# A change to a kernel

A Trainium2 kernel in raw Bass. Each change is traced through the code before it is run; then its result is given, and at the end why.

## The inputs

From the reference program:

~~~python
kernel_name = 'mk_prb_d4_jaxref_r4_b03d82'
~~~

The reference program's inputs, by name, type and shape:

~~~text
L0_attn_x: float32 [8, 512, 256]
L0_attn_time_decay: float32 [256]
L0_attn_time_first: float32 [256]
L0_attn_time_shift: float32 [1, 1, 256]
L0_attn_Wk: float32 [256, 256]
L0_attn_Wv: float32 [256, 256]
L0_attn_Wr: float32 [256, 256]
L0_attn_Wck: float32 [256, 1024]
L0_attn_Wcv: float32 [1024, 256]
L0_attn_Wcr: float32 [256, 256]
L0_attn_ln1_g: float32 [256]
L0_attn_ln1_b: float32 [256]
L0_attn_ln2_g: float32 [256]
L0_attn_ln2_b: float32 [256]
L0_ffn_input_ids: int32 [2, 128]
L0_ffn_gate_w: float32 [16, 256]
L0_ffn_gate_b: float32 [16]
L0_ffn_w13: float32 [16, 256, 256]
L0_ffn_w2: float32 [16, 256, 128]
L0_ffn_w13_s: float32 [256, 256]
L0_ffn_w2_s: float32 [256, 128]
L1_attn_Wq: float32 [256, 256]
L1_attn_Wk: float32 [256, 256]
L1_attn_Wv: float32 [256, 256]
L1_attn_Wo: float32 [256, 256]
L1_attn_gamma: float32 [16]
L1_attn_beta: float32 [16]
L1_ffn_weight: float32 [256, 256]
L1_ffn_alpha: float32 [1]
L1_ffn_bias: float32 [256]
L2_attn_W_qkvf: float32 [1024, 256]
L2_attn_W_conv: float32 [16, 16, 4]
L2_attn_W_proj: float32 [256, 256]
L2_attn_W_ff1: float32 [256, 1024]
L2_attn_W_ff2: float32 [1024, 256]
L2_attn_ln1_g: float32 [256]
L2_attn_ln1_b: float32 [256]
L2_attn_ln2_g: float32 [256]
L2_attn_ln2_b: float32 [256]
L2_ffn_router_w: float32 [8, 256]
L2_ffn_up_proj: float32 [8, 256, 512]
L2_ffn_down_proj: float32 [8, 256, 256]
L3_attn_W_qkv: float32 [256, 768]
L3_attn_b_qkv: float32 [768]
L3_attn_W_vconv: float32 [256, 3]
L3_ffn_gamma1: float32 [256]
L3_ffn_Wq: float32 [256, 256]
L3_ffn_bq: float32 [256]
L3_ffn_Wdown: float32 [256, 64]
L3_ffn_bdown: float32 [64]
L3_ffn_Wup: float32 [64, 512]
L3_ffn_bup: float32 [512]
L3_ffn_Wo: float32 [256, 256]
L3_ffn_bo: float32 [256]
L3_ffn_gamma2: float32 [256]
L3_ffn_Wg: float32 [256, 8]
L3_ffn_bg: float32 [8]
L3_ffn_We: float32 [8, 256, 256]
~~~

## The kernel

This version passes the check below. Parts that the changes do not touch are left out, as marked.

~~~python
from contextlib import ExitStack
import concourse.bass as bass
from concourse import mybir
F32 = mybir.dt.float32
ALU = mybir.AluOpType
ACT = mybir.ActivationFunctionType
AX = mybir.AxisListType
P = 128
B, T, D = 8, 512, 256
KD = D // P
TT = T // P
NT = B * TT
LN_EPS = 1e-5
ONE = 1
DMA = 16
class Room:
    def __init__(self, nc, stack, phase):
        self.nc, self.stack, self.phase = nc, stack, phase
        self.sems = []
        stack.callback(self.clear)
    def block(self):
        nc = self.nc
        for n, sem in enumerate(self.sems):
# ... lines 24 to 32 left out
    def sb(self, name, *shape):
        return self.stack.enter_context(self.nc.sbuf_tensor(f"{self.phase}_{name}", [P, *shape], F32))
    def ps(self, name, *shape):
        return self.stack.enter_context(self.nc.psum_tensor(f"{self.phase}_{name}", [P, *shape], F32))
    def sem(self, name):
        self.sems.append(self.stack.enter_context(self.nc.semaphore(f"{self.phase}_{name}")))
        return self.sems[-1]
# ... lines 40 to 46 left out
    def __init__(self, nc, room, name, keep, eps=None):
        self.nc, self.neg_half = nc, keep.neg_half
        self.eps = keep.eps if eps is None else eps
        self.always = keep.always
        self.stats = room.sb(f"{name}_stats", TT, 6)
        self.moments = room.sb(f"{name}_moments", TT, 2)
        self.var_eps = room.sb(f"{name}_var_eps", TT)
        self.rstd = room.sb(f"{name}_rstd", TT)
        self.stats_done = room.sem(f"{name}_stats_done")
        self.moments_done = room.sem(f"{name}_moments_done")
        self.eps_added = room.sem(f"{name}_eps_added")
        self.rstd_done = room.sem(f"{name}_rstd_done")
# ... lines 59 to 80 left out
    def __init__(self, room, name, banks):
        self.ps = room.ps(name, banks, T)
        self.is_filled = [room.sem(f"{name}_filled{n}") for n in range(banks)]
        self.is_freed = [room.sem(f"{name}_freed{n}") for n in range(banks)]
        self.place = {}
    def take(self, *work):
        use, n = divmod(len(self.place), len(self.is_filled))
        self.place[work] = n, use
# ... lines 89 to 105 left out
RATIO_MAX = 1e24
WAVES0 = ((0, 3), (3, B))
WAVE_TILES = tuple((end - first) * TT * TOP0 + EXPERTS0 - 1 for first, end in WAVES0)
LIST_AT = (0, -(-WAVE_TILES[0] // 4) * 4)
TILES0 = LIST_AT[1] + WAVE_TILES[1]
MOST_TILES = max(WAVE_TILES)
HIDE = -3e38
class Routing:
    def __init__(self, nc, room, keep, wave):
        self.nc, self.keep, self.wave = nc, keep, wave
        first, end = WAVES0[wave]
        self.tiles = slice(TT * first, TT * end)
        self.c = c = TT * (end - first)
        self.work = [room.sb(f"work{n}", c * EXPERTS0) for n in range(2)]
        self.picked = [room.sb(f"picked{n}", c, EXPERTS0) for n in range(TOP0)]
        self.either = room.sb("either", c, EXPERTS0)
        self.more = room.sb("more", EXPERTS0, c)
        self.best = room.sb("best", c)
        self.used = room.sb("used", 3, EXPERTS0)
        self.past = room.sb("past", -(-WAVE_TILES[wave] // 2), EXPERTS0)
        self.expert_of = room.sb("expert_of", MOST_TILES + 1)
        self.slot = room.sb("slot", TOP0, c)
        self.share = room.sb("share", TOP0, c)
        self.share_sum = room.sb("share_sum", c)
        self.step, self.counted = room.sem("route_step"), room.sem("counted")
        self.counts_read, self.slots_ready = room.sem("counts_read"), room.sem("slots_ready")
        self.experts_ready, self.weighed = room.sem("experts_ready"), room.sem("weighed")
        at = 0
        self.table = {}
        for name, size in (("rank", EXPERTS0), ("threshold", NT), ("tile", MOST_TILES),
                           ("again0", EXPERTS0 * TT * WAVES0[0][1]), ("again1", EXPERTS0 * TT * (B - WAVES0[1][0]))):
            self.table[name] = keep.counting[:, at:at + size]
            at += size
# ... lines 139 to 143 left out
        nc, step, c = self.nc, self.step, self.c
# ... lines 145 to 187 left out
    def vector_place(self, dve, between):
        nc, keep, step, c, used = self.nc, self.keep, self.step, self.c, self.used
        totals = self.work[0][:].rearrange("p (e t) -> p e t", e=EXPERTS0)
        over = self.work[1][:].rearrange("p (e t) -> p e t", e=EXPERTS0)
        place = self.work[1][:].rearrange("p (t e) -> p t e", e=EXPERTS0)
# ... lines 193 to 225 left out
        for n in range(TOP0):
            dve.wait_ge(step, ONE + 35 + 2 * n)
            nc.vector.tensor_tensor(self.either[:], self.picked[n][:], place, ALU.mult).then_inc(step, 1)
# ... lines 229 to 233 left out
        nc.vector.tensor_copy(keep.slot_int[:, :, self.tiles], self.slot[:]).then_inc(self.slots_ready, 1)
        between()
        half = -(-WAVE_TILES[self.wave] // 2)
        for n in range(2):
# ... lines 238 to 240 left out
            nc.vector.tensor_tensor(self.past[:, 0:m, :], self.by_expert(used[:, 1, :], m),
                                    self.table["tile"][:, half * n:half * n + m].rearrange("p (j a) -> p j a", a=1)
                                    .broadcast_to([P, m, EXPERTS0]), ALU.is_le).then_inc(step, 1)
# ... lines 244 to 249 left out
        end = WAVE_TILES[self.wave]
# ... lines 251 to 254 left out
        at = LIST_AT[self.wave]
        nc.vector.tensor_copy(keep.expert_int[:, at:at + end], self.expert_of[:, 0:end]).then_inc(self.experts_ready, 1)
        between()
    def vector_weigh(self, dve, between):
        nc, step, c = self.nc, self.weighed, self.c
        dve.wait_ge(self.step, ONE + 43)
        for n in range(TOP0):
# ... lines 262 to 267 left out
            nc.vector.tensor_reduce(self.share[:, n, :], self.either[:], AX.X, ALU.add).then_inc(step, 1)
            between()
        dve.wait_ge(step, ONE + 8)
        nc.vector.tensor_reduce(self.share_sum[:], self.share[:].rearrange("p n t -> p t n"), AX.X, ALU.add).then_inc(step, 1)
        between()
        dve.wait_ge(step, ONE + 9)
        nc.vector.reciprocal(self.share_sum[:], self.share_sum[:]).then_inc(step, 1)
        between()
        dve.wait_ge(step, ONE + 10)
        nc.vector.scalar_tensor_tensor(
            out=self.keep.gate0[:, :, self.tiles], in0=self.share[:], scalar=ROUTE_SCALE,
            in1=self.share_sum[:].rearrange("p (a t) -> p a t", a=1).broadcast_to([P, TOP0, c]),
# ... lines 280 to 285 stand in the diff
        room = Room(nc, stack, "p0")
        ident, x_res, rows, scan = keep.ident, keep.x_res, keep.rows0, keep.scan
        w_kvr = room.sb("w_kvr", KD, 3 * D)
        w_gate = room.sb("w_gate", KD, EXPERTS0)
        gate_b = room.sb("gate_b", EXPERTS0)
        w13s = room.sb("w13s", KD, 2 * INTER0)
        w2s = room.sb("w2s", D)
# ... lines 293 to 301 stand in the diff
        hidden = room.sb("hidden", T)
        ps_x = room.ps("ps_x", KD, T)
        ps_h = room.ps("ps_h", KD, T)
        ps_k = room.ps("ps_k", KD, T)
        ps_v = room.ps("ps_v", KD, T)
# ... lines 307 to 309 left out
        weights_in, cols_in, x_in = room.sem("weights_in"), room.sem("cols_in"), room.sem("x_in")
        xn_saved, v_saved, r_saved = room.sem("xn_saved"), room.sem("v_saved"), room.sem("r_saved")
        setup_done = room.sem("setup_done")
        xn_ready, hn_ready = room.sem("xn_ready"), room.sem("hn_ready")
        xn_turned, hn_turned = room.sem("xn_turned"), room.sem("hn_turned")
        xnT_ready, hT_ready = room.sem("xnT_ready"), room.sem("hT_ready")
        projected = room.sem("projected")
        k_out, v_out, r_out = room.sem("k_out"), room.sem("v_out"), room.sem("r_out")
        gated, scores_ready, biased_ready = room.sem("gated"), room.sem("scores_ready"), room.sem("biased_ready")
        tables_in = room.sem("tables_in")
# ... lines 320 to 328 stand in the diff
        def nothing():
# ... lines 330 to 337 stand in the diff
            for dst, src in ((w_kvr[:], io.l0_w_kvr),
                             (w_gate[:], io.l0_w_gate), (gate_b[:], io.l0_gate_b), (w13s[:], io.l0_w13s),
                             (w2s[:], io.l0_w2s)):
# ... lines 341 to 377 stand in the diff
                dve.wait_ge(scores_ready, ONE + i + 1)
                nc.vector.tensor_tensor(keep.biased[:, batch(i), :], keep.scores[:, batch(i), :],
                                        gate_b[:].rearrange("p (a e) -> p a e", a=1).broadcast_to([P, TT, EXPERTS0]),
# ... lines 381 to 394 stand in the diff
                    norms(i + 1)
# ... lines 396 to 398 left out
                if i == WAVE_END - 1:
                    dve.wait_ge(tables_in, ONE + 2 * DMA)
                    dve.wait_ge(setup_done, ONE + 5)
# ... lines 402 to 407 left out
        def _(pool):
            def scatter(first, last):
                for t in range(first, last):
                    for n in range(TOP0):
                        nc.gpsimd.indirect_dma_start(
                            io.sorted0_scratch, bass.IndirectOffsetOnAxis(ap=keep.slot_int[:, n, t:t + 1], axis=0),
                            rows[:, t, :], None).then_inc(keep.scattered0[0], DMA)
# ... lines 415 to 425 left out
        def _(act):
            act.wait_ge(keep.always, 1)
            def clear_list(n):
                first, last = (0, LIST_AT[1], TILES0)[n:n + 2]
                act.dma_start(io.sorted0_scratch[P * first:P * last].rearrange("(a p) d -> p a d", p=P),
                              keep.zero[:].rearrange("p (a d) -> p a d", a=1).broadcast_to([P, last - first, D])
                              ).then_inc(keep.zeroed0[n], DMA)
            act.wait_ge(cols_in, ONE + DMA)
            act.wait_ge(setup_done, ONE + 5)
# ... lines 435 to 442 stand in the diff
                act.wait_ge(up_done, ONE + i)
                nc.scalar.copy(xnT[:], ps_x[:]).then_inc(xnT_ready, 1)
# ... lines 445 to 456 stand in the diff
                                     ACT.Sigmoid).then_inc(scores_ready, 1)
                act.wait_ge(up_done, ONE + i + 1)
                act.wait_ge(hidden_ready, ONE + i)
# ... lines 460 to 469 stand in the diff
            for i in range(1, B):
# ... lines 471 to 477 left out
        def _(pe):
            pe.wait_ge(weights_in, ONE + 5 * DMA)
            pe.wait_ge(setup_done, ONE + 5)
            def turn_rows(i):
                pe.wait_ge(xn_ready, ONE + i + 1)
# ... lines 483 to 485 left out
                for k in range(KD):
                    for t in range(TT):
                        last = nc.tensor.transpose(ps_x[:, k, t * P:(t + 1) * P], rows[:, TT * i + t, k * P:(k + 1) * P], ident[:])
                last.then_inc(xn_turned, 1)
                pe.wait_ge(hn_ready, ONE + i + 1)
                pe.wait_ge(r_out, ONE + i)
                for k in range(KD):
                    for t in range(TT):
                        last = nc.tensor.transpose(ps_h[:, k, t * P:(t + 1) * P], hn[:, t, k * P:(k + 1) * P], ident[:])
                last.then_inc(hn_turned, 1)
            def products(i):
                pe.wait_ge(hT_ready, ONE + i + 1)
                pe.wait_ge(silu_ready, ONE + i)
                pe.wait_ge(hidden_ready, ONE + i)
                for n, ps in enumerate((ps_k, ps_v, ps_h)):
                    if n == 1:
# ... lines 502 to 509 stand in the diff
                    for k in range(KD):
# ... lines 511 to 513 left out
                pe.wait_ge(k_out, ONE + i + 1)
                for m in range(2):
                    for k in range(KD):
                        last = nc.tensor.matmul(ps_k[:, m, :], w13s[:, k, m * INTER0:(m + 1) * INTER0], xnT[:, k, :],
                                                start=(k == 0), stop=(k == KD - 1))
                last.then_inc(up_done, 1)
            def shared_down(i):
                pe.wait_ge(hidden_ready, ONE + i + 1)
                pe.wait_ge(v_out, ONE + i + 1)
# ... lines 523 to 535 left out
                    routing.tensor_count(pe, totals, upto)
            shared_down(B - 1)
# ... lines 538 to 544 stand in the diff
    with ExitStack() as stack:
        room = Room(nc, stack, "p1")
        ident, scan = keep.ident, keep.scan
        w_expert = room.sb("w_expert", EXPERTS0, 2 * 2 * INTER0 + D)
        sorted_in = [room.sb(f"sorted_in{n}", PER_LOAD0, D) for n in range(2)]
        sortedT = [room.sb(f"sortedT{n}", KD, P) for n in range(2)]
        silu_g = [room.sb(f"silu_g{n}", INTER0) for n in range(2)]
# ... lines 552 to 559 stand in the diff
        expert_in = room.sem("expert_in")
# ... lines 561 to 567 stand in the diff
        @block.tensor
        def _(pe):
# ... lines 570 to 612 left out
        def _(sp):
# ... lines 614 to 616 left out
            for g in range(LOADS0 + 2):
# ... lines 618 to 626 left out
                if g >= 2:
                    done = tiles0_of(g - 2)
                    sp.wait_ge(*side.when_freed("down", done[-1]))
                    at, n = P * done[0], len(done)
# ... lines 631 to 635 left out
        def _(pool):
            pool.wait_ge(routing.slots_ready, ONE + 1)
            pool.wait_ge(keep.zeroed0[1], DMA)
            for t in range(TT * WAVES0[1][0], NT):
                for n in range(TOP0):
                    nc.gpsimd.indirect_dma_start(
                        io.sorted0_scratch, bass.IndirectOffsetOnAxis(ap=keep.slot_int[:, n, t:t + 1], axis=0),
# ... lines 643 to 678 stand in the diff
                h = half_step()
                if h in due:
                    hide(next(tiles))
                return h
            routing.vector_pick(dve, half_step)
            for _ in range(6):
                half_step()
# ... lines 686 to 688 left out
            while pace() is not None:
                pass
            for j in tiles:
                hide(j)
        @block.scalar
        def _(act):
# ... lines 695 to 705 left out
            def hidden_columns(j):
# ... lines 707 to 709 left out
                nc.scalar.copy(hiddenT[j % 2][:], side.bank("hidden", j)[:, 0:P]).then_inc(side.freed("hidden", j), 1)
            def y_rows(j):
# ... lines 712 to 715 left out
                nc.scalar.copy(y_out[g % 2][:, j % PER_LOAD0, :], side.bank("down", j)[:, 0:D]).then_inc(side.freed("down", j), 1)
# ... lines 717 to 725 left out
def layer0_mix(nc, io, keep):
    FF = 4 * D
    NF = FF // P
    with ExitStack() as stack:
        room = Room(nc, stack, "p2")
        ident, x_res, rows, scan = keep.ident, keep.x_res, keep.rows0, keep.scan
# ... lines 732 to 734 left out
        cols = room.sb("cols", KD, 4)
        bonus = room.sb("bonus", KD)
        ones = room.sb("ones", 1)
        v_sb = room.sb("v_sb", KD, T)
        r_sb = room.sb("r_sb", KD, T)
# ... lines 740 to 747 left out
        hT = room.sb("hT", KD, T + 1)
# ... lines 749 to 752 left out
        weights_in, cols_in, setup_done = room.sem("weights_in"), room.sem("cols_in"), room.sem("setup_done")
# ... lines 754 to 763 left out
        def own_rows(i, n, t):
            return TT * TOP0 * (i % 2) + TT * n + t
# ... lines 766 to 834 left out
        def _(sp):
            def load_batch(i):
                sp.wait_ge(y_ready, ONE + i)
                sp.dma_start(v_sb[:], io.v_scratch[i]).then_inc(v_in, DMA)
                sp.dma_start(r_sb[:], io.r_scratch[i]).then_inc(r_in, DMA)
            def load_rows(i):
                sp.wait_ge(x1_ready, ONE + 2 * i)
                sp.dma_start(xn[:], io.xn_scratch[i]).then_inc(xn_in, DMA)
            sp.dma_start(cols[:], io.l0_cols2).then_inc(cols_in, DMA)
# ... lines 844 to 854 left out
        def _(pool):
# ... lines 856 to 871 left out
            def gather(i):
                if i >= 2:
                    pool.wait_ge(combined, ONE + i - 1)
                for n in range(TOP0):
# ... lines 876 to 882 stand in the diff
            read_q(1)
# ... lines 884 to 891 left out
        def _(dve):
            dve.wait_ge(cols_in, ONE + DMA)
            nc.vector.tensor_copy(hT[:, :, 0:1], cols[:, :, 2:3]).then_inc(setup_done, 1)
            nc.vector.memset(total[:, :, 0:1], 0.0).then_inc(setup_done, 1)
            nc.vector.memset(ones[:], 1.0).then_inc(setup_done, 1)
            def values(i):
                dve.wait_ge(q_read, ONE + i + 1)
                dve.wait_ge(v_in, ONE + DMA * (i + 1))
                nc.vector.reciprocal(inv[:], inv[:]).then_inc(chain, 1)
# ... lines 901 to 904 left out
                nc.vector.reciprocal(den[:], den[:]).then_inc(chain, 1)
# ... lines 906 to 922 left out
                nc.vector.tensor_tensor(y[:], y[:], r_sb[:], ALU.mult).then_inc(y_ready, 1)
# ... lines 924 to 935 left out
            def measure(i):
# ... lines 937 to 939 left out
                xb = x_res[:, TT * i:TT * (i + 1), :]
                nc.vector.tensor_tensor(xb, xb, x1[:], ALU.add).then_inc(x1_added, 1)
            def finish(i):
                for half in range(2):
                    dve.wait_ge(rr_ready, ONE + 2 * i + half + 1)
                    dve.wait_ge(*side.when_filled("kv", i, half))
                    nc.vector.tensor_tensor(halves(rr, half), side.bank("kv", i, half), halves(rr, half),
# ... lines 947 to 950 left out
                xb = x_res[:, TT * i:TT * (i + 1), :]
                nc.vector.tensor_tensor(xb, xb, rr[:], ALU.add).then_inc(batch_done, 1)
            def combine(i):
                dve.wait_ge(batch_done, ONE + i + 1)
                dve.wait_ge(gathered[i], DMA * TOP0 * TT)
                for n in range(TOP0):
                    if n:
                        dve.wait_ge(part_combined, ONE + (TOP0 - 1) * i + n)
# ... lines 959 to 965 stand in the diff
            values(0)
            new_rows(0)
# ... lines 968 to 983 left out
        def _(act):
            act.wait_ge(cols_in, ONE + DMA)
            nc.scalar.activation(bonus[:], cols[:, :, 3], ACT.Exp).then_inc(setup_done, 1)
            act.wait_ge(setup_done, ONE + 4)
            def rows_normalised(i):
# ... lines 989 to 992 left out
                for t in range(TT):
                    last = nc.scalar.activation(hn[:, t, :], x1[:, t, :], ACT.Identity, bias=neg_mean[:, 1, t:t + 1],
                                                scale=ln.rstd[:, t:t + 1])
                last.then_inc(hn_ready, 1)
            def columns(i):
# ... lines 998 to 1000 left out
                for k in range(KD):
                    act.wait_ge(*side.when_filled("hn", i, k))
                    nc.scalar.activation(hT[:, k, 1:T + 1], side.bank("hn", i, k), ACT.Identity, bias=cols[:, k, 1:2],
                                         scale=cols[:, k, 0:1]).then_inc(side.freed("hn", i, k), 1)
# ... lines 1005 to 1037 left out
HEADS, HD = 16, 16
PER_BLOCK = P // HD
SLOT = 32
# ... lines 1041 to 1047 left out
def layer1(nc, io, keep):
    with ExitStack() as stack:
        room = Room(nc, stack, "a1")
        ident, x_res = keep.ident, keep.x_res
# ... lines 1052 to 1055 left out
        bias = room.sb("bias", D)
# ... lines 1057 to 1079 left out
        v_sb = [room.sb(f"v_sb{n}", TT, HEADS, SLOT) for n in range(2)]
# ... lines 1081 to 1091 left out
        xn_ready, bias_added = room.sem("xn_ready"), room.sem("bias_added")
# ... lines 1093 to 1560 left out
NEG = -1e30
# ... lines 1562 to 1566 left out
        room = Room(nc, stack, "a2")
        ident, x_res = keep.ident, keep.x_res
# ... lines 1569 to 1571 left out
        cols = room.sb("cols", KD, 2)
# ... lines 1573 to 1576 left out
        hT = [room.sb(f"hT{n}", KD, T) for n in range(2)]
# ... lines 1578 to 1583 left out
        v_sb = room.sb("v_sb", TT, HEADS, SLOT)
# ... lines 1585 to 1605 left out
        xn_ready, xn_saved, hn_ready = room.sem("xn_ready"), room.sem("xn_saved"), room.sem("hn_ready")
# ... lines 1607 to 2265 left out
        room = Room(nc, stack, "b2")
        ident, x_res = keep.ident, keep.x_res
# ... lines 2268 to 2271 left out
        cols = room.sb("cols", KD, 2)
# ... lines 2273 to 2275 left out
        rows = room.sb("rows", NT, D)
# ... lines 2277 to 2279 left out
        hT = room.sb("hT", KD, T)
# ... lines 2281 to 2296 left out
        slot_int = stack.enter_context(nc.sbuf_tensor("b2_slot_int", [P, 2, NT], mybir.dt.int32))
# ... lines 2298 to 2593 left out
            def place():
                dve.wait_ge(*side.when_filled("count"))
                totals = side.bank("count")[:, 0:NE].rearrange("p (t e) -> p t e", e=EXPERTS2)
                upto = side.bank("count")[:, NE:2 * NE].rearrange("p (t e) -> p t e", e=EXPERTS2)
                nc.vector.tensor_copy(running[:], totals.rearrange("p t e -> p e t")).then_inc(route_step, 1)
                dve.wait_ge(route_step, ONE + 17)
                flat = running[:].rearrange("p e t -> p (e t)")
                nc.vector.tensor_tensor_scan(more[:].rearrange("p e t -> p (e t)"), counting[:, AGAIN], flat, 0.0,
                                             ALU.mult, ALU.add).then_inc(route_step, 1)
                dve.wait_ge(route_step, ONE + 18)
                full = more[:, :, NT - 1:NT].broadcast_to([P, EXPERTS2, NT])
                limits = counting[:, THRESHOLD].rearrange("p (a n) -> p a n", a=1).broadcast_to([P, EXPERTS2, NT])
                nc.vector.tensor_tensor(running[:], full, limits, ALU.is_gt).then_inc(route_step, 1)
                dve.wait_ge(route_step, ONE + 19)
                nc.vector.tensor_reduce(used[:, 0, :], running[:], AX.X, ALU.add).then_inc(route_step, 1)
                dve.wait_ge(route_step, ONE + 20)
                nc.vector.tensor_tensor_scan(used[:, 1, :], ones[:, 0:EXPERTS2], used[:, 0, :], 0.0,
                                             ALU.mult, ALU.add).then_inc(route_step, 1)
                dve.wait_ge(route_step, ONE + 21)
                nc.vector.tensor_tensor(used[:, 2, :], used[:, 1, :], used[:, 0, :], ALU.subtract).then_inc(route_step, 1)
                dve.wait_ge(route_step, ONE + 22)
                nc.vector.tensor_scalar(used[:, 2, :], used[:, 2, :], float(P), -1.0, ALU.mult, ALU.add).then_inc(route_step, 1)
                nc.vector.tensor_tensor(work[0][:], more[:].rearrange("p e t -> p t e"), totals, ALU.subtract).then_inc(route_step, 1)
                dve.wait_ge(route_step, ONE + 24)
                nc.vector.tensor_tensor(work[0][:], work[0][:], upto, ALU.add).then_inc(side.freed("count"), 1)
                dve.wait_ge(*side.when_freed("count"))
                nc.vector.tensor_tensor(work[0][:], work[0][:], by_expert(used[:, 2, :], NT), ALU.add).then_inc(route_step, 1)
                dve.wait_ge(route_step, ONE + 25)
                for n in range(2):
                    done = nc.vector.tensor_tensor(picked[n][:], picked[n][:], work[0][:], ALU.mult)
                done.then_inc(route_step, 1)
                dve.wait_ge(route_step, ONE + 26)
                for n in range(2):
                    done = nc.vector.tensor_reduce(slot[:, n, :], picked[n][:], AX.X, ALU.add)
                done.then_inc(route_step, 1)
                dve.wait_ge(route_step, ONE + 27)
                nc.vector.tensor_copy(slot_int[:], slot[:]).then_inc(slots_ready, 1)
                nc.vector.tensor_tensor(past[:], by_expert(used[:, 1, :], TILES2),
                                        counting[:, TILE].rearrange("p (j a) -> p j a", a=1).broadcast_to([P, TILES2, EXPERTS2]),
                                        ALU.is_le).then_inc(route_step, 1)
                dve.wait_ge(route_step, ONE + 28)
                nc.vector.tensor_reduce(expert_of[:], past[:], AX.X, ALU.add).then_inc(route_step, 1)
                dve.wait_ge(route_step, ONE + 29)
                nc.vector.tensor_scalar(expert_of[:], expert_of[:], float(EXPERTS2 - 1), None, ALU.min).then_inc(route_step, 1)
                dve.wait_ge(route_step, ONE + 30)
                nc.vector.tensor_copy(expert_int[:], expert_of[:]).then_inc(experts_ready, 1)
# ... lines 2640 to 2789 left out
def layer3(nc, io, keep):
    with ExitStack() as stack:
        room = Room(nc, stack, "c3")
        ident, x_res = keep.ident, keep.x_res
# ... lines 2794 to 2800 left out
        rows = room.sb("rows", 2 * D + EXPERTS3)
        cols = room.sb("cols", KD, 6)
# ... lines 2803 to 2855 left out
        shift_step, shift_ready, xn_ready = room.sem("shift_step"), room.sem("shift_ready"), room.sem("xn_ready")
# ... lines 2857 to 2874 left out
        TILES = PAIRS * TT
# ... lines 2876 to 2878 left out
        LAST = B - 1
# ... lines 2880 to 2888 left out
        def batch(i):
            return slice(TT * i, TT * (i + 1))
# ... lines 2891 to 3497 left out
        def _(act):
# ... lines 3499 to 3701 left out
            def h2_columns_half(half):
# ... lines 3703 to 3705 left out
                for m in range(KD):
                    last = nc.scalar.activation(h2T[:, m, 2 * half * P:(2 * half + 2) * P],
                                                side.bank("h2_half", half)[:, 2 * m * P:2 * (m + 1) * P], ACT.Copy,
                                                scale=gains[:, m, 1:2])
                last.then_inc(side.freed("h2_half", half), 1)
            def gates_half(half):
# ... lines 3712 to 3714 left out
                for t in (2 * half, 2 * half + 1):
                    last = nc.scalar.activation(gate_exp[:, t, :], neg_gate[:, t, :], ACT.Exp, bias=gate_min[:, t:t + 1],
                                                scale=-1.0, accum_out=gate_sum[:, t:t + 1])
# ... lines 3718 to 3739 left out
def build_program(nc, io):
    with ExitStack() as stack:
        keep = Names()
        room = Room(nc, stack, "all")
        keep.ident = room.sb("ident", P)
        keep.neg_half = room.sb("neg_half", 2 * P)
        keep.eps = room.sb("eps", TT)
        keep.always = room.sem("always")
        keep.zero, keep.zeroed = room.sb("zero", D), room.sem("zeroed")
        keep.scattered0 = [room.sem(f"scattered0_{n}") for n in range(2)]
        keep.scattered2 = room.sem("scattered2")
        keep.gathered0 = [room.sem(f"gathered0_{n}") for n in range(B)]
        keep.gathered2 = [room.sem(f"gathered2_{n}") for n in range(B)]
        keep.x_res = room.sb("x_res", NT, D)
        load_constants(nc, io, keep)
        with ExitStack() as layer0:
# ... lines 3756 to 3761 stand in the diff
            keep.gate0 = room0.sb("gate0", TOP0, NT)
            keep.counting = room0.sb("counting", EXPERTS0 + NT + MOST_TILES + EXPERTS0 * NT)
            keep.causal, keep.ones = room0.sb("causal", P), room0.sb("ones", P)
            keep.zeroed0 = [room0.sem(f"zeroed{n}") for n in range(2)]
# ... lines 3766 to 3773 left out
        room = Room(nc, stack, "constants")
# ... lines 3775 to 3788 left out
def kernel(**a):
# ... lines 3790 to 3797 left out
    def columns(*rows):
# ... lines 3799 to 3877 left out
    shapes.update(sorted_scratch=(TILES2 * P, D), y_scratch=(TILES2 * P, D),
                  sorted0_scratch=(TILES0 * P, D), y0_scratch=(TILES0 * P, D))
    dram.update({name: nc.dram_tensor(name, shape, F32).ap() for name, shape in shapes.items()})
    io = namedtuple("Dram", dram)(**dram)
# ... lines 3882 to 3884 left out
~~~

## The check

Each version is built for the chip and then run in the instruction-level simulator with its race detector on. The run must end, and the outputs must be finite and agree with the reference within bounds. A version can fail by a data race, a semaphore race, a deadlock, NaN or inf, wrong values, a read of memory that it has not written, or a refusal by the build. The simulator fills memory that was never written with NaN and refuses most reads of bytes that still belong to an earlier tile.

## Change 1, to the kernel above

~~~diff
--- before.py
+++ after.py
@@ -280,6 +280,41 @@
             op0=ALU.mult, op1=ALU.mult).then_inc(step, 1)
         between()
 CLEAR_BEHIND = (1, 5)
+TOGETHER = 2
+CHUNK = T // TOGETHER
+CHUNK_TILES = CHUNK // P
+SETS = B // TOGETHER
+EARLY_FROM, EARLY = SETS, ((0, 0, 8, 12, 14), (4, 4, 6, 10, 12), (4, 4, 6, 10, 12), (0, 0, 6, 10, 0))
+EARLY_HALVES = sum(sum(pieces) for pieces in EARLY)
+def sorted_tile(i, t):
+    group = SETS * (t // CHUNK_TILES) + i // TOGETHER
+    return TT * group + CHUNK_TILES * (i % TOGETHER) + t % CHUNK_TILES
+class Recurrence:
+    def __init__(self, nc, keep, step, first, end):
+        self.nc, self.keep, self.step, self.first = nc, keep, step, first // 2
+        self.halves = iter(range(first, end))
+    def grow(self, dve, t):
+        nc, scan, share, new = self.nc, self.keep.scan, self.keep.share, self.keep.new
+        if t > self.first:
+            dve.wait_ge(self.step, ONE + 5 * (t - self.first))
+        nc.vector.scalar_tensor_tensor(out=new[:, 0, :], in0=scan[:, t, :], scalar=1.0, in1=scan[:, t + 1, :],
+                                       op0=ALU.add, op1=ALU.mult).then_inc(self.step, 1)
+        nc.vector.scalar_tensor_tensor(out=new[:, 1, :], in0=share[:, 0, :], scalar=1.0, in1=share[:, 1, :],
+                                       op0=ALU.min, op1=ALU.add).then_inc(self.step, 1)
+    def settle(self, dve, t):
+        nc, scan, share, new = self.nc, self.keep.scan, self.keep.share, self.keep.new
+        dve.wait_ge(self.step, ONE + 5 * (t - self.first) + 2)
+        nc.vector.reciprocal(share[:, 0, :], new[:, 0, :]).then_inc(self.step, 1)
+        nc.vector.scalar_tensor_tensor(out=share[:, 1, :], in0=new[:, 0, :], scalar=1.0, in1=new[:, 1, :],
+                                       op0=ALU.min, op1=ALU.mult).then_inc(self.step, 1)
+        nc.vector.scalar_tensor_tensor(
+            out=scan[:, t + 1, :], in0=new[:, 0, :],
+            scalar=RATIO_MAX, in1=new[:, 1, :], op0=ALU.min, op1=ALU.mult).then_inc(self.step, 1)
+    def half_step(self, dve):
+        h = next(self.halves, None)
+        if h is not None:
+            (self.settle if h % 2 else self.grow)(dve, h // 2)
+        return h
 def layer0_project(nc, io, keep):
     WAVE_END = WAVES0[0][1]
     with ExitStack() as stack:
@@ -293,9 +328,11 @@
         cols = room.sb("cols", KD, 4)
         hn = room.sb("hn", TT, D)
         xnT = room.sb("xnT", KD, T)
-        hT = room.sb("hT", KD, T + 1)
-        k_sb = room.sb("k_sb", KD, T + 1)
-        dk = room.sb("dk", KD, T)
+        hT = room.sb("hT", KD, TOGETHER, CHUNK + 1)
+        h_edge = [room.sb(f"h_edge{n}", KD, B) for n in range(2)]
+        k_sb = room.sb("k_sb", KD * TOGETHER, CHUNK + 2)
+        k_edge = [room.sb(f"k_edge{n}", KD, B) for n in range(2)]
+        dk = room.sb("dk", KD * TOGETHER, CHUNK + 1)
         v_sb = room.sb("v_sb", KD, T)
         r_sb = room.sb("r_sb", KD, T)
         silu_g = room.sb("silu_g", T)
@@ -320,9 +357,21 @@
         dk_ready, decayed = room.sem("dk_ready"), room.sem("decayed")
         up_done, silu_ready = room.sem("up_done"), room.sem("silu_ready")
         hidden_ready, down_done, shared_added = room.sem("hidden_ready"), room.sem("down_done"), room.sem("shared_added")
+        step, share_set = room.sem("step"), room.sem("share_set")
+        recurrence = Recurrence(nc, keep, step, 0, EARLY_HALVES)
+        assert EARLY_HALVES % 2 == 0 and EARLY_HALVES // 2 < CHUNK
         block = room.block()
-        def x_tiles(i, t):
-            return x_res[:, TT * i + t, :]
+        def place(g):
+            return divmod(g, SETS)
+        def members(g):
+            first = TOGETHER * (g % SETS)
+            return slice(first, first + TOGETHER)
+        def times(g):
+            first = CHUNK_TILES * (g // SETS)
+            return slice(first, first + CHUNK_TILES)
+        def x_tiles(g, n):
+            chunk, which = place(g)
+            return x_res[:, TT * (TOGETHER * which + n // CHUNK_TILES) + CHUNK_TILES * chunk + n % CHUNK_TILES, :]
         def batch(i):
             return slice(TT * i, TT * (i + 1))
         totals, upto = ps_x[:, 0, 0:routing.c * EXPERTS0], ps_x[:, 1, 0:routing.c * EXPERTS0]
@@ -330,8 +379,11 @@
             pass
         @block.sync
         def _(sp):
-            def load_x(i):
-                sp.dma_start(x_res[:, batch(i), :], io.x[i]).then_inc(x_in, DMA)
+            def load_x(g):
+                chunk, which = place(g)
+                for i in range(members(g).start, members(g).stop):
+                    at = TT * i + CHUNK_TILES * chunk
+                    sp.dma_start(x_res[:, at:at + CHUNK_TILES, :], io.x[i][:, times(g), :]).then_inc(x_in, DMA)
             load_x(0)
             sp.dma_start(cols[:], io.l0_cols).then_inc(cols_in, DMA)
             n = 0
@@ -341,37 +393,54 @@
                 sp.dma_start(dst, src).then_inc(weights_in, DMA)
                 n += 1
             assert n == 5
-            def save(i):
-                sp.wait_ge(xn_ready, ONE + i + 1)
-                sp.dma_start(io.xn_scratch[i], rows[:, batch(i), :]).then_inc(xn_saved, DMA)
-                sp.wait_ge(v_out, ONE + i + 1)
-                sp.dma_start(io.v_scratch[i], v_sb[:]).then_inc(v_saved, DMA)
-                sp.wait_ge(r_out, ONE + i + 1)
-                sp.dma_start(io.r_scratch[i], r_sb[:]).then_inc(r_saved, DMA)
+            def save(g):
+                chunk, which = place(g)
+                columns = slice(CHUNK * chunk, CHUNK * (chunk + 1))
+                sp.wait_ge(xn_ready, ONE + g + 1)
+                for j in range(TOGETHER):
+                    at = TT * g + CHUNK_TILES * j
+                    sp.dma_start(io.xn_scratch[TOGETHER * which + j][:, times(g), :], rows[:, at:at + CHUNK_TILES, :]
+                                 ).then_inc(xn_saved, DMA)
+                sp.wait_ge(v_out, ONE + g + 1)
+                for j in range(TOGETHER):
+                    sp.dma_start(io.v_scratch[TOGETHER * which + j][:, :, columns], v_sb[:, :, j * CHUNK:(j + 1) * CHUNK]
+                                 ).then_inc(v_saved, DMA)
+                sp.wait_ge(r_out, ONE + g + 1)
+                for j in range(TOGETHER):
+                    sp.dma_start(io.r_scratch[TOGETHER * which + j][:, :, columns], r_sb[:, :, j * CHUNK:(j + 1) * CHUNK]
+                                 ).then_inc(r_saved, DMA)
             for i in range(B):
                 if i + 1 < B:
-                    sp.wait_ge(x_in, ONE + DMA * (i + 1))
+                    sp.wait_ge(x_in, ONE + DMA * TOGETHER * (i + 1))
                     load_x(i + 1)
                 if i == 1:
                     sp.dma_start(keep.counting[:], io.l0_counting).then_inc(tables_in, DMA)
                     sp.dma_start(keep.causal[:], io.causal).then_inc(tables_in, DMA)
                 save(i)
             for done in (xn_saved, v_saved, r_saved):
-                sp.wait_ge(done, ONE + DMA * B)
+                sp.wait_ge(done, ONE + DMA * TOGETHER * B)
         @block.vector
         def _(dve):
-            nc.vector.memset(k_sb[:, :, T:T + 1], 0.0).then_inc(setup_done, 1)
+            nc.vector.memset(k_sb[:], 0.0).then_inc(setup_done, 1)
             nc.vector.memset(keep.ones[:], 1.0).then_inc(setup_done, 1)
             nc.vector.memset(keep.expert_int[:], 0).then_inc(setup_done, 1)
             dve.wait_ge(cols_in, ONE + DMA)
-            nc.vector.tensor_copy(hT[:, :, 0:1], cols[:, :, 2:3]).then_inc(setup_done, 1)
+            nc.vector.tensor_copy(hT[:, :, :, 0], cols[:, :, 2:3].broadcast_to([P, KD, TOGETHER])).then_inc(setup_done, 1)
             nc.vector.memset(scan[:, 0, :], 0.0).then_inc(setup_done, 1)
+            nc.vector.memset(keep.share[:, 0, :], 1.0).then_inc(share_set, 1)
+            nc.vector.memset(keep.share[:, 1, :], 0.0).then_inc(share_set, 1)
+            def steps(i, piece):
+                if i >= EARLY_FROM:
+                    for _ in range(EARLY[i - EARLY_FROM][piece]):
+                        recurrence.half_step(dve)
             def norms(i):
-                dve.wait_ge(x_in, ONE + DMA * (i + 1))
+                dve.wait_ge(x_in, ONE + DMA * TOGETHER * (i + 1))
                 ln_a.vector_moments(dve, lambda t: x_tiles(i, t), i)
+                steps(i - 1, 0)
                 ln_a.vector_apply(dve, lambda t: x_tiles(i, t), lambda t: rows[:, TT * i + t, :], i).then_inc(xn_ready, 1)
                 dve.wait_ge(xn_ready, ONE + i + 1)
                 ln_b.vector_moments(dve, lambda t: rows[:, TT * i + t, :], i)
+                steps(i - 1, 1)
                 dve.wait_ge(hn_turned, ONE + i)
                 ln_b.vector_apply(dve, lambda t: rows[:, TT * i + t, :], lambda t: hn[:, t, :], i).then_inc(hn_ready, 1)
             def rest(i):
@@ -381,14 +450,21 @@
                                         ALU.add).then_inc(biased_ready, 1)
                 dve.wait_ge(k_out, ONE + i + 1)
                 dve.wait_ge(decayed, ONE + i)
-                nc.vector.tensor_tensor(dk[:], k_sb[:, :, 0:T], k_sb[:, :, 1:T + 1],
+                nc.vector.tensor_tensor(dk[:], k_sb[:, :, 0:CHUNK + 1], k_sb[:, :, 1:CHUNK + 2],
                                         ALU.subtract).then_inc(dk_ready, 1)
+                if i == EARLY_FROM:
+                    dve.wait_ge(decayed, ONE + SETS)
+                    dve.wait_ge(share_set, ONE + 2)
+                steps(i, 2)
                 dve.wait_ge(silu_ready, ONE + i + 1)
                 dve.wait_ge(down_done, ONE + i)
                 nc.vector.tensor_tensor(hidden[:], silu_g[:], ps_k[:, 1, :], ALU.mult).then_inc(hidden_ready, 1)
+                steps(i, 3)
                 dve.wait_ge(down_done, ONE + i + 1)
-                xb = x_res[:, batch(i), :].rearrange("p a d -> p (a d)")
-                nc.vector.tensor_tensor(xb, xb, ps_v[:].rearrange("p a d -> p (a d)"), ALU.add).then_inc(shared_added, 1)
+                xb = x_res[:].rearrange("p (b t) d -> p b (t d)", t=TT)[:, members(i), times(i).start * D:times(i).stop * D]
+                nc.vector.tensor_tensor(xb, xb, ps_v[:].rearrange("p a d -> p (a d)").rearrange("p (j x) -> p j x", j=TOGETHER),
+                                        ALU.add).then_inc(shared_added, 1)
+                steps(i, 4)
             norms(0)
             for i in range(B):
                 if i + 1 < B:
@@ -435,8 +511,16 @@
             def rows_turned(i):
                 act.wait_ge(hn_turned, ONE + i + 1)
                 act.wait_ge(projected, ONE + 3 * i)
+                chunk, which = place(i)
+                if chunk:
+                    act.wait_ge(hT_ready, ONE + i - SETS + 1)
+                    nc.scalar.copy(hT[:, :, :, 0], h_edge[(chunk - 1) % 2][:, :, members(i)])
                 for k in range(KD):
-                    last = nc.scalar.activation(hT[:, k, 1:T + 1], ps_h[:, k, :], ACT.Identity,
+                    turned = ps_h[:, k, :].rearrange("p (j c) -> p j c", j=TOGETHER)
+                    if chunk + 1 < TOGETHER:
+                        nc.scalar.activation(h_edge[chunk % 2][:, k, members(i)], turned[:, :, CHUNK - 1], ACT.Identity,
+                                             bias=cols[:, k, 1:2], scale=cols[:, k, 0:1])
+                    last = nc.scalar.activation(hT[:, k, :, 1:CHUNK + 1], turned, ACT.Identity,
                                                 bias=cols[:, k, 1:2], scale=cols[:, k, 0:1])
                 last.then_inc(hT_ready, 1)
                 act.wait_ge(xn_turned, ONE + i + 1)
@@ -445,12 +529,19 @@
             def results(i):
                 act.wait_ge(projected, ONE + 3 * i + 1)
                 act.wait_ge(dk_ready, ONE + i)
-                nc.scalar.copy(k_sb[:, :, 0:T], ps_k[:]).then_inc(k_out, 1)
+                chunk, which = place(i)
+                if chunk:
+                    act.wait_ge(k_out, ONE + i - SETS + 1)
+                    nc.scalar.copy(k_sb[:, :, 0].rearrange("p (k j) -> p k j", k=KD), k_edge[(chunk - 1) % 2][:, :, members(i)])
+                if chunk + 1 < TOGETHER:
+                    nc.scalar.copy(k_edge[chunk % 2][:, :, members(i)],
+                                   ps_k[:].rearrange("p k (j c) -> p k j c", j=TOGETHER)[:, :, :, CHUNK - 1])
+                nc.scalar.copy(k_sb[:, :, 1:CHUNK + 1], ps_k[:].rearrange("p k (j c) -> p (k j) c", j=TOGETHER)).then_inc(k_out, 1)
                 act.wait_ge(projected, ONE + 3 * i + 2)
-                act.wait_ge(v_saved, ONE + DMA * i)
+                act.wait_ge(v_saved, ONE + DMA * TOGETHER * i)
                 nc.scalar.copy(v_sb[:], ps_v[:]).then_inc(v_out, 1)
                 act.wait_ge(projected, ONE + 3 * i + 3)
-                act.wait_ge(r_saved, ONE + DMA * i)
+                act.wait_ge(r_saved, ONE + DMA * TOGETHER * i)
                 nc.scalar.activation(r_sb[:], ps_h[:], ACT.Sigmoid).then_inc(r_out, 1)
                 act.wait_ge(gated, ONE + i + 1)
                 nc.scalar.activation(keep.scores[:, batch(i), :], ps_x[:, 0, 0:TT * EXPERTS0].rearrange("p (t e) -> p t e", t=TT),
@@ -460,10 +551,13 @@
                 nc.scalar.activation(silu_g[:], ps_k[:, 0, :], ACT.Silu).then_inc(silu_ready, 1)
             def decays(i):
                 act.wait_ge(dk_ready, ONE + i + 1)
+                chunk, which = place(i)
+                first, end = (0 if chunk else 1), (CHUNK if chunk + 1 < TOGETHER else CHUNK + 1)
                 for k in range(KD):
-                    last = nc.scalar.activation(
-                        scan[:, 1:T + 1, B * k + i], dk[:, k, :],
-                        ACT.Exp, bias=cols[:, k, 3:4])
+                    out = scan[:, CHUNK * chunk + first:CHUNK * chunk + end, B * k + members(i).start:B * k + members(i).stop]
+                    last = nc.scalar.activation(out.rearrange("p t b -> p b t"),
+                                                dk[:, TOGETHER * k:TOGETHER * (k + 1), first:end],
+                                                ACT.Exp, bias=cols[:, k, 3:4])
                 last.then_inc(decayed, 1)
             rows_turned(0)
             results(0)
@@ -502,8 +596,8 @@
                         pe.wait_ge(shared_added, ONE + i)
                     for m in range(KD):
                         for k in range(KD):
-                            last = nc.tensor.matmul(ps[:, m, :], w_kvr[:, k, n * D + m * P:n * D + (m + 1) * P],
-                                                    hT[:, k, 0:T], start=(k == 0), stop=(k == KD - 1))
+                            last = nc.tensor.matmul(ps[:, m, :].rearrange("p (j c) -> p j c", j=TOGETHER), w_kvr[:, k, n * D + m * P:n * D + (m + 1) * P],
+                                                    hT[:, k, :, 0:CHUNK], start=(k == 0), stop=(k == KD - 1))
                     last.then_inc(projected, 1)
                 pe.wait_ge(xnT_ready, ONE + i + 1)
                 for t in range(TT):
@@ -538,7 +632,7 @@
 PER_LOAD0 = 4
 LOADS0 = -(-TILES0 // PER_LOAD0)
 FIRST_LIST_LOADS = LIST_AT[1] // PER_LOAD0
-HIDE_FROM, HIDE_EVERY = 80, (117, 20)
+HIDE_FROM, HIDE_EVERY = EARLY_HALVES + 80, (101, 20)
 def tiles0_of(load):
     return range(PER_LOAD0 * load, min(PER_LOAD0 * (load + 1), TILES0))
 def layer0_experts(nc, io, keep):
@@ -552,8 +646,6 @@
         hidden = [room.sb(f"hidden{n}", INTER0) for n in range(2)]
         hiddenT = [room.sb(f"hiddenT{n}", P) for n in range(2)]
         y_out = [room.sb(f"y_out{n}", PER_LOAD0, D) for n in range(2)]
-        new = room.sb("new", 2, KD * B)
-        share = room.sb("bounded", 2, KD * B)
         ps_totals, ps_upto = room.ps("ps_totals", T), room.ps("ps_upto", T)
         side = Ring(room, "side", 6)
         routing = Routing(nc, room, keep, 1)
@@ -561,7 +653,8 @@
         sorted_landed = [room.sem(f"sorted_landed{n}") for n in range(2)]
         y_stored = [room.sem(f"y_stored{n}") for n in range(2)]
         silu_ready = room.sem("silu_ready")
-        step, share_set = room.sem("step"), room.sem("share_set")
+        step = room.sem("step")
+        recurrence = Recurrence(nc, keep, step, EARLY_HALVES, 2 * T)
         block = room.block()
         totals, upto = (ps[:, 0:routing.c * EXPERTS0] for ps in (ps_totals, ps_upto))
         UP = 2 * INTER0
@@ -643,36 +736,15 @@
                         keep.rows0[:, t, :], None).then_inc(keep.scattered0[1], DMA)
         @block.vector
         def _(dve):
-            nc.vector.memset(share[:, 0, :], 1.0).then_inc(share_set, 1)
-            nc.vector.memset(share[:, 1, :], 0.0).then_inc(share_set, 1)
-            dve.wait_ge(share_set, ONE + 2)
-            def grow(t):
-                if t:
-                    dve.wait_ge(step, ONE + 5 * t)
-                nc.vector.scalar_tensor_tensor(out=new[:, 0, :], in0=scan[:, t, :], scalar=1.0, in1=scan[:, t + 1, :],
-                                               op0=ALU.add, op1=ALU.mult).then_inc(step, 1)
-                nc.vector.scalar_tensor_tensor(out=new[:, 1, :], in0=share[:, 0, :], scalar=1.0, in1=share[:, 1, :],
-                                               op0=ALU.min, op1=ALU.add).then_inc(step, 1)
-            def settle(t):
-                dve.wait_ge(step, ONE + 5 * t + 2)
-                nc.vector.reciprocal(share[:, 0, :], new[:, 0, :]).then_inc(step, 1)
-                nc.vector.scalar_tensor_tensor(out=share[:, 1, :], in0=new[:, 0, :], scalar=1.0, in1=new[:, 1, :],
-                                               op0=ALU.min, op1=ALU.mult).then_inc(step, 1)
-                nc.vector.scalar_tensor_tensor(
-                    out=scan[:, t + 1, :], in0=new[:, 0, :],
-                    scalar=RATIO_MAX, in1=new[:, 1, :], op0=ALU.min, op1=ALU.mult).then_inc(step, 1)
             def hide(j):
                 dve.wait_ge(silu_ready, ONE + j + 1)
                 if j >= 2:
                     dve.wait_ge(*side.when_filled("hidden", j - 2))
                 nc.vector.tensor_tensor(hidden[j % 2][:], silu_g[j % 2][:], side.bank("up", j)[:, INTER0:UP],
                                         ALU.mult).then_inc(side.freed("up", j), 1)
-            halves, tiles = iter(range(2 * T)), iter(range(TILES0))
+            tiles = iter(range(TILES0))
             def half_step():
-                h = next(halves, None)
-                if h is not None:
-                    (settle if h % 2 else grow)(h // 2)
-                return h
+                return recurrence.half_step(dve)
             due = {HIDE_FROM + HIDE_EVERY[0] * j // HIDE_EVERY[1] for j in range(TILES0)}
             assert len(due) == TILES0
             def pace():
@@ -876,7 +948,7 @@
                     for t in range(TT):
                         nc.gpsimd.indirect_dma_start(
                             rows[:, own_rows(i, n, t), :], None, io.y0_scratch,
-                            bass.IndirectOffsetOnAxis(ap=keep.slot_int[:, n, TT * i + t:TT * i + t + 1], axis=0)
+                            bass.IndirectOffsetOnAxis(ap=keep.slot_int[:, n, sorted_tile(i, t):sorted_tile(i, t) + 1], axis=0)
                             ).then_inc(gathered[i], DMA)
             pool.wait_ge(setup_done, ONE + 4)
             read_q(0)
@@ -959,7 +1031,7 @@
                     for t in range(TT):
                         tile = TT * i + t
                         last = nc.vector.scalar_tensor_tensor(
-                            out=x_res[:, tile, :], in0=rows[:, own_rows(i, n, t), :], scalar=keep.gate0[:, n, tile:tile + 1],
+                            out=x_res[:, tile, :], in0=rows[:, own_rows(i, n, t), :], scalar=keep.gate0[:, n, sorted_tile(i, t):sorted_tile(i, t) + 1],
                             in1=x_res[:, tile, :], op0=ALU.mult, op1=ALU.add)
                     last.then_inc(part_combined if n < TOP0 - 1 else combined, 1)
             dve.wait_ge(setup_done, ONE + 4)
@@ -3756,6 +3828,7 @@
             room0 = Room(nc, layer0, "k0")
             keep.scan = room0.sb("scan", T + 1, KD * B)
             keep.rows0 = room0.sb("rows0", NT, D)
+            keep.share, keep.new = room0.sb("share", 2, KD * B), room0.sb("new", 2, KD * B)
             keep.scores, keep.biased = room0.sb("scores", NT, EXPERTS0), room0.sb("biased", NT, EXPERTS0)
             keep.slot_int = layer0.enter_context(nc.sbuf_tensor("k0_slot_int", [P, TOP0, NT], mybir.dt.int32))
             keep.expert_int = layer0.enter_context(nc.sbuf_tensor("k0_expert_int", [P, TILES0], mybir.dt.int32))
~~~

### Trace

1. Inventory of the diff.
- Module constants: `TOGETHER = 2`, `CHUNK` 256, `CHUNK_TILES` 2, `SETS` 4, the `EARLY` table, `sorted_tile`, class `Recurrence`.
- Buffers: `hT` [P,2,2,257], `h_edge`, `k_sb` [P,4,258], `k_edge`, `dk` [P,4,257]; new p0 semaphores `step` and `share_set`.
- Sync engine: loads and saves in pairs, with `x_in`, `xn_saved`, `v_saved`, `r_saved` counting 32 per group.
- Vector: setup memsets, early recurrence pieces, the `x_res` add by members.
- Scalar: edge copies, `k_sb` shifted by one, `scan` written by chunk. Tensor: product views.
- p1: `new`, `share` and `share_set` removed, recurrence resumed, `HIDE_FROM` and `HIDE_EVERY` changed.
- p2: `sorted_tile` in the gather and the gate. `keep.share` and `keep.new` allocated.

2. Do the group indices agree? Group g has chunk g//4 and batches 2(g%4), +1. For g=0, `x_tiles` n=0..3 gives x_res tiles 0, 1, 4, 5. For g=5: chunk 1, which 1, tiles 10, 11, 14, 15. The rows lie at 4g+n. `sorted_tile(2, 2)` has group 4·1+1=5, hence 20+0+0=20, and g=5 n=0 is x_res tile 10 = 4·2+2. For (7,3): group 7, 28+2+1=31; g=7 n=3 is 4·7+3=31. The map is a bijection, so slots and gates are read where the routing put them. `combine` still writes natural tiles, and `gate0[:, n, sorted_tile(i, t)...]` pairs with them.

3. Can the loads be miscounted? `load_x(0)` raises `x_in` by 32. The sync queue waits `ONE + DMA * TOGETHER * (i + 1)` before `load_x(i + 1)`, so at i=0 both copies have landed, and at i=6 it waits ONE+224. The DMA page warns that two transfers sharing a semaphore can satisfy a partial wait; here every wait of the sync queue before the next load is for the full total of everything issued. Destinations are disjoint tile pairs. Closed by that wait.

4. Saves. Scalar waits `v_saved` at ONE+32i before rewriting `v_sb`; save(i) is issued only after `v_out` ONE+i+1, so later copies cannot fill the count. `r_saved` is the same. `rows` is not rewritten in p0's printed part, and the final waits are for ONE+256, eight groups times 32. Shapes for g=4: `io.v_scratch[b][:, :, 256:512]` against `v_sb[:, :, j*256:...]`, both [P,2,256].

5. Shifted columns in `hT`. Column 0 is set by Vector before `setup_done` ONE+5 (increments: three memsets, copy, scan memset, which make five), and Scalar and Tensor both wait for it. The broadcast [P,2,1] to [P,2,2] matches `hT[:, :, :, 0]`. Groups 0 to 3 write only 1:257, so column 0 keeps the initial state. Group 0 stores token 255 of both batches in `h_edge[0][:, k, 0:2]`. Group 4 waits `projected` ONE+12, so group 3's reads are done, and `hT_ready` ONE+1, which covers the edge writes of group 0. It copies columns 0:2 of the edge. Group 7 uses 6:8 after ONE+4. The products read 0:256, tokens -1..254 or 255..510. The edge copies carry no increment, but the later `last.then_inc(hT_ready, 1)` stands behind them on Scalar, a strict FIFO engine.

6. Is the product legal? Output `ps[:, m, :]` viewed as [P,2,256] is 512 fp32 in one bank; the moving operand is [P,2,256] with steps 257 and 1. Dim 0 alone gives partitions. Both extents are equal and `start` is on k=0.

7. `k_sb`. Slot 0 is the preceding k, 1..256 the chunk, 257 stays 0 from the whole-buffer memset. `dk[m] = k_sb[m] - k_sb[m+1]`. Chunk 0 takes m=1..255, token differences 0..254, into scan rows 1..255. Chunk 1 takes m=0..256, differences 255..511, into rows 256..512; the last is k[511]-0, and scan has 513 rows. No row is missed or written twice. Columns are 8k+2·which and the next, and `dk[:, 2k:2k+2]` follows "(k j)". Extents are [P,2,255] and [P,2,257] on both sides.

8. Ordering there. For group 4, `dk_ready` ONE+4 precedes every rewrite of `k_sb`, and `k_out` ONE+1 covers the edge written by group 0. The `k_edge` copy reads `ps_k` before the copy that increments `k_out`, and Tensor waits `k_out` ONE+i+1 before writing `ps_k` again. No PSUM overlap arises from it.

9. Early recurrence count: 34+36+36+16=122 halves, 61 steps. In the loop, `norms(5)` at i=4 asks for `steps(4, 0)` = 0, so nothing starts before the readiness waits in `rest(4)`. At i=5 `norms(6)` takes 4 and 4. At i=7 there is no `norms(8)`, and pieces 0 and 1 there are 0. All 122 are consumed, and p1 resumes at 122 with `first` 61.

10. What must be ready at grow(0)? Rows 1..255 from Scalar: `decayed` ONE+4. `share`: `share_set` ONE+2. Row 0: its memset increments `setup_done`, and Vector waits `setup_done` ONE+5 at i=2. The `decayed` wait equals the one already placed before `dk` at i=4, so it adds no cycle. Step values: grow(1) waits ONE+5, settle(1) ONE+7, settle(60) ONE+302. Vector touches rows 0..61 while Scalar writes rows 256 and up: disjoint even as spans.

11. Does p1 lose an order? At t=61 grow has no wait, settle waits ONE+2 on a fresh `step`, and grow(62) waits ONE+5. Row 61, `share` and rows written by Scalar come from the previous block. The block's end is in left-out lines; the earlier p1 read Scalar's p0 scan rows with no wait in its printed lines, which points to a barrier but does not display it. The removed `share_set` wait protected only the memsets, which have moved too.

12. Pacing: due = 202+101j//20, distinct because the step exceeds 5. Halves start at 122, so the first hide comes 80 halves in, as earlier. If the halves run out, `for j in tiles: hide(j)` finishes. `hide` depends on no recurrence half.

13. The `x_res` add. For g=5 it is batches 2 and 3, columns 512:1024 of (t d), shape [P,2,512]. `ps_v` flattened and split in two gives [P,2,512], with tiles 0,1 then 2,3, the order of `x_tiles` provided the left-out down product writes tile by tile. There is one PSUM input. The load of the next group touches other tiles.

14. Space and names. Growth in p0 is 8+128+24+128+16 bytes plus 256 in keep; the total cannot be formed. "k0_share" and "p0_share" differ by phase. `keep.share` is allocated before p0 runs. Two semaphores are added to p0, one leaves p1.

15. Weighing: no printed line yields a fault. The riskiest new access is the early recurrence on `scan` while Scalar still fills it, closed by `dve.wait_ge(decayed, ONE + SETS)` and the row split. What remains is in left-out waits on the changed counts, and in space. The forecast is a pass.

Verdict before the run: it passes the check (chance of passing: 88 in 100).

### Result

The version passed the check. It also gave the right result on a Trainium2 chip.

## Why change 1 passed

A near version failed with a data race:

~~~text
RaceCondition: Single-core race (core 0)
READ(k0_scan) without proper synchronization with prior op WRITE(k0_scan) which is Activation instruction #56, but this READ is only synchronized with Activation instructions through #51.
Prior Instruction I-1507 : ACT Activation wait:S[p0_dk_ready]>=5 out=[dt.float32@k0_scan_set+22:[[8208, 128], [1, 2], [16, 255]]] in=[dt.float32@p0_dk_set+1:[[1028, 128], [257, 2], [1, 255]], dt.float32@p0_cols_set+3:[[8, 128], [1, 1]], 1, 0] func=ActivationFunctionType.Exp 
[cut]
~~~

From that version to this one:

~~~diff
--- before.py
+++ after.py
@@ -285,5 +285,5 @@
 CHUNK_TILES = CHUNK // P
 SETS = B // TOGETHER
-EARLY_FROM, EARLY = SETS, ((4, 4, 6, 10, 12),) * 3 + ((0, 0, 6, 10, 0),)
+EARLY_FROM, EARLY = SETS, ((0, 0, 8, 12, 14), (4, 4, 6, 10, 12), (4, 4, 6, 10, 12), (0, 0, 6, 10, 0))
 EARLY_HALVES = sum(sum(pieces) for pieces in EARLY)
 def sorted_tile(i, t):
~~~

The easiest place to break was the first early read of `scan`. `grow(0)` reads `scan[:, t + 1, :]`, row 1 across all 16 columns, and those columns come from the decays of groups 0 to 3. Vector may start only after `decayed` reaches `ONE + SETS`, and that wait stands in `rest(4)`.

`norms(5)` calls `steps(4, 0)` and `steps(4, 1)`. The row `(0, 0, 8, 12, 14)` makes both empty, so the first half step is in `steps(4, 2)`, after `dve.wait_ge(decayed, ONE + i)` at i=4 and the repeated `ONE + SETS` wait.

The near version had `(4, 4, 6, 10, 12)` there. Its message names the writer: I-1507 waits `S[p0_dk_ready]>=5`, which is i=3. It writes from offset 22 (row 1, columns 6 and 7) over 255 rows: group 3, k=0. Before `norms(5)` the last printed `decayed` wait is `ONE + 3`, in `rest(3)`, which does not cover it. The READ is not printed; it is likely `grow(0)`. The rule comes from the message and the code: a cross-engine read needs a wait, or a barrier, that covers the writer.

Later Scalar decays write rows 256 and up, while the early part touches rows 0 to 61.

The trace in hindsight. The forecast was right. Step 9 decided it: it saw that `steps(4, 0)` is empty, so nothing starts before the waits in `rest(4)`. Step 10 named the needed `decayed` value, ONE+4, and the row split. The order of `norms` and `rest` in the loop is partly left out, and the near version's message supports it. Step 11 rested on the left-out block end, step 13 on the left-out down product and step 14 on an unformed total. The pass settles these for the simulator and the build; the chip run gave the right result too.

To carry over. When part of a recurrence moves ahead into another engine's production loop, find the first call that really executes a step, and check that the wait for every producer group whose columns it reads stands before that call, not merely in the same iteration.
